# A change to a kernel

A Trainium2 kernel in raw Bass. Each change is traced through the code before it is run; then its result is given, and at the end why.

## The inputs

From the reference program:

~~~python
kernel_name = 'mk_gnn_preln_d4_gnn_r8_22ed6f'
~~~

The reference program's inputs, by name, type and shape:

~~~text
x: float32 [6250, 64]
src: int32 [200000]
dst: int32 [200000]
edge_attr_16: float32 [200000, 16]
edge_attr_8: float32 [200000, 8]
edge_weight: float32 [200000]
L0_gnn_W: float32 [3, 64, 64]
L0_gnn_b: float32 [3, 64]
L1_gnn_W1: float32 [64, 80]
L1_gnn_W2: float32 [64, 64]
L1_gnn_att_l: float32 [64]
L1_gnn_att_r: float32 [64]
L1_gnn_bias: float32 [64]
L1_gnn_ln_gamma: float32 [64]
L1_gnn_ln_beta: float32 [64]
L2_gnn_W1: float32 [136, 64]
L2_gnn_b1: float32 [64]
L2_gnn_W2: float32 [64, 64]
L2_gnn_b2: float32 [64]
L3_gnn_W: float32 [64, 64]
L3_gnn_attn_l: float32 [64]
L3_gnn_attn_r: float32 [64]
L3_gnn_bias: float32 [64]
~~~

## The kernel

This version passes the check below. Parts that the changes do not touch are left out, as marked.

~~~python
import math
from contextlib import ExitStack
import numpy as np
import concourse.bass as bass
from concourse import mybir
F32 = mybir.dt.float32
I32 = mybir.dt.int32
BF16 = mybir.dt.bfloat16
ALU = mybir.AluOpType
ACT = mybir.ActivationFunctionType
AX = mybir.AxisListType
P = 128
N_NODES = 6250
N_EDGES = 200000
D = 64
LAYERS = 3
D16, D8 = 16, 8
T = -(-N_NODES // P)
TP = -(-T // 4) * 4
# ... lines 20 to 25 stand in the diff
CA = 4
BODY_A = 8
NGR = KC // 2
NCH = NGR // BODY
NG = -(-(-(-N_EDGES // GE) + T - 1) // BODY) * BODY
PLACED = [2, 3, 5, 9, 15, 15]
ACT_BINS = 28
NS = 2 * 1024
SCHED = 7
SCHED_A = 4
PAY = 32
NO_DST = 8192
W_AT, SRC_AT, DST_AT, E16_AT, E8_AT = 0, 1, 2, 3, 19
ROW = D + 1
NGA = KC // CA
NA = -(-(-(-N_EDGES // (CA * P)) + T - 1) // BODY_A) * BODY_A
ITER_A = NA // BODY_A
RING_A = 8
PEELED_A = 9
RING = 4
COLS = RING * 2 * BODY
ITER = NG // BODY
PASSES = 6
PIECE = BODY
AHEAD = 5
ON_CHIP = 4
ON_CHIP_E = 2
RING_E = 7
SLOTS = 8
TILES_A_STEP = 4
STEPS_N = TP // 4
PAD_TILES = TP - T
NO_SCORE = -2.0 ** 60
BIG = 2.0 ** 100
START = 2.0 ** 90
MAX_NORM = 1.0 - 0.004
ATANH_MAX = math.atanh(MAX_NORM)
LN_EPS = 1e-5
assert 7 * KC <= CA * NA + 2 * NG + BODY * 2 * D8 + COLS * ROW and RING_A * 2 * BODY * ROW <= COLS * ROW + 2 * TP * D + TP * ROW
assert STEPS_N % 2 == 1 and KC % (2 * BODY) == 0 and NCH % RING == 1
assert NCH * BODY_A == NGA and (NCH - PEELED_A) % RING_A == 0 and NA - NGA <= RING_A * BODY_A - 2 * BODY_A
assert P * SCHED_A >= NA + BODY_A and NGA < 512 and ITER_A == NCH + 6
assert NG - NGR <= RING * BODY - BODY and NG - NGR >= T - 1
assert max(PLACED) * 2 * SLAB <= 512 and sum(PLACED) * 2 * SLAB == KC and KC % (2 * SLAB) == 0
assert NS * P >= N_EDGES and P * SCHED >= NG + BODY and P * SCHED >= NGR + 2 * BODY
C_ID, C_TRI, C_IOTA, C_ONE, C_BIN, C_GRP = 0, P, 2 * P, 3 * P, 4 * P, 4 * P + NB
C_GRP_A = C_GRP + SCHED
C_PAD = C_GRP_A + SCHED_A
C_MID = C_PAD + PAD_TILES
C_ROW = C_MID + NB
C_ALL = C_ROW + 1
B_GCN, B_BIAS, B_GAMMA, B_BETA, B_B1, B_B2, B_BIAS3 = 0, 3, 4, 5, 6, 7, 8
N_ROWS = 9
N_SMALL = 40
def need(eng, sem, value):
    if isinstance(value, int) and value <= 0:
        return
    eng.wait_ge(sem, value)
class Own:
    def __init__(self, eng, sem):
        self.eng, self.sem, self.n = eng, sem, 0
    def wait(self):
        need(self.eng, self.sem, self.n)
    def count(self, instruction):
        instruction.then_inc(self.sem, 1)
        self.n = self.n + 1
def build(nc, d, out):
    with ExitStack() as ctx:
        def sb(name, shape, dt=F32):
            return ctx.enter_context(nc.sbuf_tensor(name, shape, dt))
        def sem(name):
            return ctx.enter_context(nc.semaphore(name))
        X = sb("X", [P, TP, D])
        MASK_END, SRCI_END = CA * NA, CA * NA + 2 * NG
        G_START = SRCI_END + BODY * 2 * D8
        UZ_START = G_START + COLS * ROW
        Y_START = UZ_START + 2 * TP * D
        area = sb("area", [P, Y_START + TP * ROW])
        UZ = area[:, UZ_START:Y_START].rearrange("p (h t c) -> p h t c", h=2, c=D)
        U, Z = UZ[:, 0, :, :], UZ[:, 1, :, :]
# ... lines 106 to 121 left out
        SRC = sb("SRC", [P, KC + 2 * BODY], I32)
        EAV = sb("EAV", [P, CA * NA])
        DLA = sb("DLA", [P, CA * NA])
        bucket, mask, signs, rank, dst_raw, pos, pos_hi = (area[:, i * KC:(i + 1) * KC] for i in range(7))
# ... lines 126 to 134 left out
        slab = y_flat[:, 0:2 * SLAB * PAY].rearrange("p (h s c) -> p h s c", h=2, c=PAY)
        slab_pos = sb("slab_pos", [P, 2, SLAB], I32)
# ... lines 137 to 187 left out
        OH = sb("OH", [P, 8, 2, P])
        OHB = sb("OHB", [P, 8, 2, P], BF16)
        OH_A = OH[:, :, :, :].rearrange("p q s c -> p (q s c)").rearrange("p (q s c) -> p q s c", q=4, s=CA)
        OHB_A = OHB[:, :, :, :].rearrange("p q s c -> p (q s c)").rearrange("p (q s c) -> p q s c", q=4, s=CA)
        EL = sb("EL", [P, 8, CA])
        pair = sb("pair", [P, 8, 2])
        E8S = sb("E8S", [P, 8, P], BF16)
        small_ring = {n: sb("r_" + n, [P, 8]) for n in ("dm", "corr", "gm", "a1", "a2")}
        V = sb("V", [P, 4, 2, P])
        V_A = V[:, :, :, :].rearrange("p r s c -> p (r s c)").rearrange("p (r s c) -> p r s c", r=2, s=CA)
        RES = sb("RES", [P, LAG + NA + BODY_A])
        RESw = sb("RESw", [P, BODY_A + LAG])
        DLw = sb("DLw", [P, 2 * BODY])
        u_, w_, arg_ = (sb("e_" + n, [P, 8, CA]) for n in ("u", "w", "arg"))
        oh_flat = OH[:, :, :, :].rearrange("p q s c -> p (q s c)")
        H = oh_flat[:, 0:4 * 2 * D].rearrange("p (r s c) -> p r s c", s=2, c=D)
        RB = oh_flat[:, 8 * D:8 * D + 4 * 3 * ROW].bitcast(BF16).rearrange("p (r s k c) -> p r s k c", s=2, k=3, c=ROW)
        ZR = sb("ZR", [P, 4, 2, ROW])
        ZR_A = ZR[:, :, :, :].rearrange("p r s c -> p (r s c)").rearrange("p (r s c) -> p r s c", r=2, s=CA)
        v_flat = V[:, :, :, :].rearrange("p r s c -> p (r s c)")
        gid = v_flat[:, 0:NG]
        E8P = v_flat.bitcast(BF16).rearrange("p (g k c) -> p g k c", k=8, c=2 * D8)
        e8_flat = v_flat.bitcast(BF16).rearrange("p (g c) -> p g c", c=P)
        e8_rest = prod16
        we_f, we_rest = oh_flat[:, 0:P].rearrange("p (h c) -> p h c", h=2), oh_flat[:, P:2 * P]
        we_parts = oh_flat[:, 2 * P:4 * P].bitcast(BF16).rearrange("p (k c) -> p k c", c=P)
        we_low = oh_flat[:, 4 * P:4 * P + 2]
        E8T = sb("E8T", [P, 4, P], BF16)
        chosen = sb("chosen", [P, ON_CHIP])
        code = OHB[:, :, :, :].rearrange("p q s c -> p (q s c)")[:, 0:ON_CHIP * P]
        tile_rows = [t_.bitcast(BF16) if t_ is v_flat else t_ for t_ in
                     (OHT[:, :, :].rearrange("p r e -> p (r e)"), v_flat)]
        parts_e = [Z[:, :, :].rearrange("p t c -> p (t c)").bitcast(BF16)[:, 0:34 * 3 * D].rearrange("p (t k c) -> p t k c", k=3, c=D),
                   W[:, :].bitcast(BF16)[:, 0:(T - 34) * 3 * D].rearrange("p (t k c) -> p t k c", k=3, c=D)]
        chosen_e = chosen[:, 0:ON_CHIP_E]
        zr_flat = ZR[:, :, :, :].rearrange("p r s c -> p (r s c)").bitcast(BF16)
        oh_tail = oh_flat[:, 8 * D + 4 * 3 * ROW:8 * P * 2].bitcast(BF16)
        code_e = oh_tail[:, 0:ON_CHIP_E * P]
        odd_tiles = list(range(1, T, 2))
        even_tiles = list(range(0, T, 2))
        def tile_hot_e(t):
            r = t % RING_E
            if r < 4:
                return zr_flat[:, r * ON_CHIP_E * P:(r + 1) * ON_CHIP_E * P]
            return oh_tail[:, (r - 3) * ON_CHIP_E * P:(r - 2) * ON_CHIP_E * P]
        def table_part_e(t):
            return (parts_e[0][:, t, :, :] if t < 34 else parts_e[1][:, t - 34, :, :]).rearrange("p k c -> p (k c)")
        def tile_hot(t):
            at = t % SLOTS // 2 * (ON_CHIP * P)
            return tile_rows[t % 2][:, at:at + ON_CHIP * P]
        u_parts = U[:, :, :].rearrange("p t c -> p (t c)").bitcast(BF16).rearrange("p (k t c) -> p k t c", k=2, c=D)
        Z3 = [u_parts[:, 0, :, :], u_parts[:, 1, :, :],
              EAV[:, 0:TP * D // 2].bitcast(BF16).rearrange("p (t c) -> p t c", c=D)]
        bank = [ctx.enter_context(nc.psum_tensor(f"bank{i}", [P, 512], F32)) for i in range(8)]
        ps_x = [bank[0], bank[1]]
        ps_m = [bank[2], bank[7]]
        ps_e = [bank[3], bank[4]]
        ps_a = [bank[5], bank[6]]
        ps_tt = [bank[5], bank[0]]
        ps_ty = [bank[6], bank[1]]
        ps_code = bank[4]
        ps_rows = [bank[2], bank[3], bank[7], bank[0]]
        ps_code_e, ps_rows_e = bank[1], bank[0]
        packed = nc.dram_tensor("packed", (P, NS, PAY), F32).ap()
        e8_items = nc.dram_tensor("e8_items", (P, NG * 2 * D8), F32).ap()
        packed_rows = packed.rearrange("p s c -> (p s) c")
        packed_groups = packed.rearrange("p (g s) c -> p g s c", s=2)
        packed_groups_a = packed.rearrange("p (g s) c -> p g s c", s=CA)
        table = nc.dram_tensor("table", (P * TP, ROW), F32).ap()
        sched_d = nc.dram_tensor("sched_d", (2 * P * SCHED,), I32).ap()
        sched_ad = nc.dram_tensor("sched_ad", (P * SCHED_A,), I32).ap()
        s_const, s_w, s_x, s_dst = sem("s_const"), sem("s_w"), sem("s_x"), sem("s_dst")
        first_rows = sem("first_rows")
        s_gid, win_done = sem("s_gid"), sem("win_done")
        cleared, quads_made = sem("cleared"), sem("quads_made")
        e8_out = [sem("e8_out0"), sem("e8_out1")]
        e8_in, src_in, rows_here = sem("e8_in"), sem("src_in"), sem("rows_here")
        dve_done = sem("dve_done")
        counted, prefixes = sem("counted"), sem("prefixes")
        bucket_made, signs_summed = sem("bucket_made"), sem("signs_summed")
# ... lines 268 to 274 stand in the diff
        fn_arg, fn_res = sem("fn_arg"), sem("fn_res")
        mm_src, tr_ready = sem("mm_src"), sem("tr_ready")
        blocks_made = sem("blocks_made")
        ut_ready, y_ready, y_copied = sem("ut_ready"), sem("y_ready"), sem("y_copied")
        table_made, table_stored = sem("table_made"), sem("table_stored")
        idx_ready = [sem("idx_ready0"), sem("idx_ready1")]
        gathered = [[sem(f"gathered{h}_{q}") for q in range(BODY)] for h in (0, 1, 2)]
        taken_e, squared_e, tile_made_e, tile_ready_e = sem("taken_e"), sem("squared_e"), sem("tile_made_e"), sem("tile_ready_e")
        chosen_ready_e, code_spread_e, code_ready_e = sem("chosen_ready_e"), sem("code_spread_e"), sem("code_ready_e")
        tile_used_e = sem("tile_used_e")
        go = sem("go")
        oh_ready, el_ready, x_ready = sem("oh_ready"), sem("el_ready"), sem("x_ready")
        mt_ready, v_ready, of_edge = sem("mt_ready"), sem("v_ready"), sem("of_edge")
        a_done, b_done, e_done, h_done = sem("a_done"), sem("b_done"), sem("e_done"), sem("h_done")
        rest_done, split_done = sem("rest_done"), sem("split_done")
        dm_done = sem("dm_done")
        shift_ready, arg_ready, p_ready = sem("shift_ready"), sem("arg_ready"), sem("p_ready")
        zr_ready, agg_ready, acc_done = sem("zr_ready"), sem("agg_ready"), sem("acc_done")
        oht_ready, pre_ready, r_ready = sem("oht_ready"), sem("pre_ready"), sem("r_ready")
        out_made, out_stored = sem("out_made"), sem("out_stored")
        chosen_ready, code_spread, code_ready = sem("chosen_ready"), sem("code_spread"), sem("code_ready")
        tile_ready, tile_used = sem("tile_ready"), sem("tile_used")
        taken = [sem(f"taken{k}") for k in range(ON_CHIP // 2)]
        GCN, ATT, MLP = "gcn", "att", "mlp"
        PLAN = [(GCN, 0), (GCN, NG), (GCN, 2 * NG), (ATT, 0), (MLP, 0), (ATT, NA)]
        SLOPES = {3: 0.01, 5: 0.2}
        def n_items(n):
            return NA if PLAN[n][0] == ATT else NG
        ITEMS_BEFORE = [sum(n_items(m) for m in range(n)) for n in range(PASSES)]
        ROWS_BEFORE = [sum(NGA if PLAN[m][0] == ATT else NGR for m in range(n)) for n in range(PASSES + 1)]
        SHARED = {3: 0, 4: NA, 5: NA + NG}
        WINDOWS = {3: 0, 4: 2 * ITER_A + 1, 5: 2 * ITER_A + 1 + ITER}
        def fetched(n):
            return BODY - {GCN: ON_CHIP, MLP: ON_CHIP_E, ATT: 0}[PLAN[n][0]] // 2
        LANDS = [0, 0, 0, 1, 2, 1]
        def landed(n):
            return 32 * NCH * LANDS[:n].count(LANDS[n])
        def steps(eng, body, lag, on_chip=False):
            for u in range(BODY):
                body(u, 0, on_chip)
            if on_chip:
                with nc.Fori(1, NCH, engines=[eng.engine], hint_back_edge=True) as i:
                    body(None, i, True)
            with nc.Fori(NCH if on_chip else 1, ITER, engines=[eng.engine], hint_back_edge=True) as i:
                body(None, i, False)
            for u in range(lag):
                body(u, ITER, False)
        WORD_OF, FIRST_OF = range(2)
        TOP = T * 1024 + 1023
        def steps_a(eng, body, lag):
            for first in range(2):
                for u in range(BODY_A):
                    body(u, first)
            with nc.Fori(2, ITER_A, engines=[eng.engine], hint_back_edge=True) as i:
                body(None, i)
            for u in range(lag):
                body(u, ITER_A)
        class Tiles:
            def __init__(self, words, bits):
                self.words, self.bits = words, bits
            def __getitem__(self, at):
                return self.words[at] >> self.bits
        class Slots:
            def __init__(self, words):
                self.words = words
            def __getitem__(self, at):
                return self.words[at] & 63
        loads = [0]
        def values(eng, what, n, top):
            loads[0] += 1
            regs = [eng.alloc_register(f"v{loads[0]}_{j}") for j in range(n)]
            eng.load(regs, what)
            return [eng.snap(r, donate=True, min_val=0, max_val=top) for r in regs]
        def items_of(eng, row, i, back, top):
            return values(eng, sched[0:1, row, ds(i * BODY + (LAG - back), BODY + back)], BODY + back, top)
        def quads_of(eng, i):
            return values(eng, quads[0:1, ds(i * (BODY // 4), BODY // 4 + 1)], BODY // 4 + 1, NGR - 1)
        def need_rows(eng, n, quad, u, i):
            if u % 4 == 2 or (u == 0 and isinstance(i, int)):
                eng.wait_ge(rows_here, (quad[(u + 2) // 4 if u else 0] & 1023) + (ROWS_BEFORE[n] + 1))
        def ds(start, size):
            return slice(start, start + size) if isinstance(start, int) else bass.ds(start, size)
        block = ctx.enter_context(nc.Block())
        @block.sync
        def _(sp):
            sp.dma_start(const[:, :], d["constants"]).then_inc(s_const, 16)
            sp.dma_start(dst_raw, d["dst"]).then_inc(s_dst, 16)
            small_loads = [
                (rows[:, :, :], d["rows_b"]),
                (W1_1[:, :], d["w1_1"]), (att_l[:, :], d["att_l"]),
                (att3[:, :], d["att3"]),
            ]
            for h in range(2):
                at = slice(h * D, (h + 1) * D)
                small_loads += [
                    (W0T[at, :, :], d["w0t"]), (W0P[at, :, h, 0:D], d["w0t"]),
                    (W1_1s[:, h, :], d["w1_1"][:, 0:D]), (W3T[:, h, :], d["w3t"]),
                    (RW1[at, h, 0:D], d["w1_2t"]), (RW1[at, h, D + 1:D + 2], d["att_r"]),
                    (RW2[at, h, 0:D], d["w2_1"][0:D, :]), (RW2[at, h, D:2 * D], d["w2_1"][D:2 * D, :]),
                    (W2_2[at, h, :], d["w2_2"]), (RW3[at, h, 0:D], d["w3"]),
                ]
                for k in range(h * D8, P, 2 * D8):
                    small_loads.append((we_f[k:k + D8, h, :], d["w2_1"][2 * D:2 * D + D8, :]))
            sp.wait_ge(cleared, 1)
            for to, what in small_loads:
                sp.dma_start(to, what).then_inc(s_w, 16)
            sp.dma_start(gid, d["group_ids"]).then_inc(s_gid, 16)
            sp.dma_start(X[:, 0:T, :], d["x"]).then_inc(s_x, 16)
            sp.wait_ge(sched_made, 2)
            sp.dma_start(sched_d.rearrange("(r p j) -> p r j", p=P, j=SCHED), sched_i[:, :, :]).then_inc(sched_stored, 16)
            sp.wait_ge(sched_stored, 16)
            sp.dma_start(sched[0:1, :, LAG:LAG + P * SCHED],
                         sched_d.rearrange("(a r n) -> a r n", a=1, r=2)).then_inc(sched_loaded, 16)
            sp.dma_start(sched_ad.rearrange("(p j) -> p j", p=P), sched_ai[:, :]).then_inc(sched_stored, 16)
            sp.wait_ge(sched_stored, 32)
            sp.dma_start(sched_a[0:1, LAG:LAG + P * SCHED_A], sched_ad.rearrange("(a n) -> a n", a=1)).then_inc(sched_loaded, 16)
            sp.wait_ge(pos_made, 1)
            for h in range(2):
                sp.dma_start(slab[:, h, :, :], d["payload"][:, h * SLAB:(h + 1) * SLAB, :]).then_inc(slab_in[h], 16)
                sp.dma_start(slab_pos[:, h, :], pos[:, h * SLAB:(h + 1) * SLAB]).then_inc(slab_in[h], 16)
            for j in range(len(PLACED)):
# ... lines 396 to 402 stand in the diff
            for n in range(PASSES):
                sp.wait_ge(table_made, n + 1)
                sp.dma_start(table.rearrange("(p t) c -> p (t c)", p=P),
                             Y[:, :, :].rearrange("p t c -> p (t c)")).then_inc(table_stored, 16)
                def indices(i, h):
                    if n == 0:
                        sp.wait_ge(src_in, i * (16 * BODY) + 16 * BODY)
                    sp.dma_start(idx[:, h, :], SRC[:, ds(i * (2 * BODY) + BODY * h, BODY)]).then_inc(idx_ready[h], 16)
                def rows_of(i, last):
                    for h in range(2):
                        end = min(BODY // 2 * (h + 1), fetched(n))
                        for q in range(BODY // 2 * h, end):
                            sp.wait_ge(gathered[LANDS[n]][q], i * 32 + (landed(n) + 32))
                            if PLAN[n][0] != ATT or q % 2 == 1:
                                sp.sem_inc(rows_here, 1)
                        if not last:
                            indices(i + 1, h)
                    for q in range(fetched(n), BODY):
                        if PLAN[n][0] == GCN:
                            sp.wait_ge(taken[q - fetched(n)], i + (n * NCH + 1))
                        else:
                            sp.wait_ge(taken_e, i + 1)
                        sp.sem_inc(rows_here, 1)
                for h in range(2):
                    indices(0, h)
                with sp.Fori(0, NCH - 1) as i:
                    rows_of(i, False)
                rows_of(NCH - 1, True)
            sp.wait_ge(out_made, 1)
            full = N_NODES // P
            sp.dma_start(out[0:full * P, :].rearrange("(t p) c -> p t c", p=P), X[:, 0:full, :]).then_inc(out_stored, 16)
            sp.dma_start(out[full * P:N_NODES, :], X[0:N_NODES - full * P, full, :]).then_inc(out_stored, 16)
# ... lines 435 to 448 stand in the diff
                pool.wait_ge(table_stored, 16 * (n + 1))
                def gathers(i, slot):
                    for h in range(2):
                        pool.wait_ge(idx_ready[h], i * 16 + 16 * (n * NCH + 1))
                        for q in range(BODY // 2 * h, min(BODY // 2 * (h + 1), fetched(n))):
                            if kind != ATT:
# ... lines 455 to 460 stand in the diff
                                pool.indirect_dma_start(
                                    out=(GA if kind == ATT else G)[:, slot * 2 * BODY + 2 * q + c, :], out_offset=None, in_=table,
                                    in_offset=bass.IndirectOffsetOnAxis(ap=idx[:, h, j:j + 1], axis=0),
                                ).then_inc(gathered[LANDS[n]][q], 16)
                if kind == ATT:
                    for c in range(PEELED_A):
                        gathers(c, c % RING_A)
                    with pool.Fori(0, (NCH - PEELED_A) // RING_A) as i:
                        for k in range(RING_A):
                            gathers(i * RING_A + (PEELED_A + k), (PEELED_A + k) % RING_A)
                    continue
                gathers(0, 0)
                with pool.Fori(0, NCH // RING) as i:
                    for k in range(RING):
                        gathers(i * RING + (k + 1), (k + 1) % RING)
        @block.vector
        def _(v):
            own = Own(v, dve_done)
            asked = [0]
            mm_asked = [0]
            def ask(instruction):
                instruction.then_inc(fn_arg, 1)
                asked[0] += 1
                v.wait_ge(fn_res, asked[0])
            def nodes(tile):
                return tile[:, :]
            def wide(tile):
                return tile[:, :].unsqueeze(2).to_broadcast([P, TP, D])
            def row_of(r):
                return rows[:, r, :].unsqueeze(1).to_broadcast([P, TP, D])
            A, R = small["arg"], small["res"]
            def reduce64(to, what):
                own.wait()
                own.count(v.tensor_reduce(to, what, AX.X, ALU.add))
            def tt(to, a, b, op):
                own.wait()
                own.count(v.tensor_tensor(to, a, b, op))
            def ts(to, a, s1, s2, op0, op1=ALU.bypass):
                own.wait()
                own.count(v.tensor_scalar(to, a, s1, s2, op0, op1))
            def stt(to, a, s, b, op0, op1):
                own.wait()
                own.count(v.scalar_tensor_tensor(to, a, s, b, op0, op1))
            def recip(to, a):
                own.wait()
                own.count(v.reciprocal(to, a))
            def move(to, a):
                return v.tensor_scalar(to, a, 1.0, None, ALU.mult)
            for w in (W0P[:, :, :, :], RW1[:, :, :], RW2[:, :, :], W2_2[:, :, :], RW3[:, :, :]):
                own.count(v.memset(w, 0.0))
            own.wait()
            v.memset(we_f, 0.0).then_inc(cleared, 1)
            v.wait_ge(s_const, 16)
            own.count(v.memset(X[:, T:TP, :], 0.0))
            own.count(v.memset(sched[:, :, :], 0))
            own.count(v.memset(sched_a[:, :], 0))
            own.count(v.memset(rank, 0.0))
            own.count(v.tensor_copy(iota_b[:, :], iota))
            own.count(v.tensor_copy(ident_b[:, :], ident))
            v.wait_ge(s_dst, 16)
            own.count(v.tensor_scalar(pos_hi, dst_raw, 7, None, ALU.logical_shift_right))
            own.wait()
            v.tensor_scalar(bucket, pos_hi, float(T), None, ALU.min).then_inc(bucket_made, 1)
            v.wait_ge(bucket_made, 1)
            low = NB - ACT_BINS
            at0 = own.n
            with v.Fori(0, low) as b:
                own.n = b + at0
                own.wait()
                own.count(v.tensor_scalar(mask, bucket, bins[:, bass.ds(b, 1)], 0.0, ALU.is_equal, ALU.add,
                                          accum_out=cnt[:, bass.ds(b, 1)]))
            own.n = at0 + low
            v.wait_ge(signs_summed, ACT_BINS + 1)
            tt(cnt[:, low:NB], sums[:, low:NB], sums[:, low - 1:NB - 1], ALU.subtract)
            ts(cnt[:, low:NB], cnt[:, low:NB], 0.5, None, ALU.mult)
            own.wait()
            v.tensor_copy(tot[:, :], cnt[:, :]).then_inc(counted, 1)
            v.wait_ge(prefixes, 1)
            own.count(move(tot[:, :], ps_x[0][:, NB:2 * NB]))
            own.wait()
# ... lines 541 to 562 left out
            def item_words(ks, cum_of, bits, top, to):
                n_j = ks.shape[-1]
                by_tile = [P, n_j, T]
                before = before_flat[:, 0:n_j * T].rearrange("p (j t) -> p j t", t=T)
                f0, f1 = sched_f[:, 0, 0:n_j], sched_f[:, 1, 0:n_j]
                tt(before, cum_of[:, 0:T].unsqueeze(1).to_broadcast(by_tile), ks.unsqueeze(2).to_broadcast(by_tile), ALU.is_le)
                reduce64(f0, before)
                tt(before, before, extra[:, 0:T].unsqueeze(1).to_broadcast(by_tile), ALU.mult)
                reduce64(f1, before)
# ... lines 572 to 580 left out
            before = before_flat[:, 0:SCHED * T].rearrange("p (j t) -> p j t", t=T)
            tt(before, floors[:, 0:T].unsqueeze(1).to_broadcast(by_tile), groups.unsqueeze(2).to_broadcast(by_tile), ALU.is_lt)
            tt(before, before, extra[:, 0:T].unsqueeze(1).to_broadcast(by_tile), ALU.mult)
            reduce64(sched_f[:, 0, :], before)
# ... lines 585 to 589 left out
            for units in PLACED:
                c0, c1 = c1, c1 + units * 2 * SLAB
# ... lines 592 to 594 left out
                with v.Fori(0, NB) as b:
# ... lines 596 to 621 left out
            with v.Fori(0, T) as b:
# ... lines 623 to 716 left out
            def run_pass(n):
                kind, kb = PLAN[n]
# ... lines 719 to 735 left out
                def choose(i):
                    need(v, code_spread, i + n * (NCH + 1))
                    at = i * (2 * BODY) + (2 * BODY - ON_CHIP)
                    if n == 0:
                        v.wait_ge(src_in, i * (16 * BODY) + 16 * BODY)
                    move(chosen[:, :], SRC[:, ds(at, ON_CHIP)]).then_inc(chosen_ready, 1)
# ... lines 742 to 748 left out
                def take_rows(i):
                    v.wait_ge(tile_used, i * T + (n * NCH * T + T))
                    need(v, agg_ready, i * BODY + gb)
                    for k in range(ON_CHIP // 2):
                        q = BODY - ON_CHIP // 2 + k
# ... lines 754 to 797 left out
                def add_up(g, r, t):
# ... lines 799 to 801 left out
                    if kind == GCN:
# ... lines 803 to 806 left out
                lag = {GCN: 1, MLP: 7}[kind]
                def step(u, i, t, cols, quad, on_chip):
# ... lines 809 to 813 left out
                    if kind == MLP:
# ... lines 815 to 861 left out
                def windows(i):
                    if kind == GCN:
# ... lines 864 to 866 left out
                    if not last:
                        if kind == MLP:
# ... lines 869 to 871 left out
                def body(u, i, on_chip):
                    for u in range(BODY) if u is None else [u]:
                        if u == 0:
# ... lines 875 to 877 left out
                            if kind != MLP:
# ... lines 879 to 881 left out
                if kind == GCN:
                    choose(0)
                if kind == MLP:
                    choose_e(0)
                clear_sums()
                if n > 0:
# ... lines 888 to 896 left out
                    for lo, hi, on_chip in ((1, NCH, True), (NCH, ITER, False)):
                        with nc.Fori(lo, hi, engines=[v.engine], hint_back_edge=True) as i:
# ... lines 899 to 913 left out
                with v.Fori(1, ITER - AHEAD) as i:
# ... lines 915 to 918 left out
                with v.Fori(ITER - AHEAD, NCH) as i:
                    body(None, i, True)
                with v.Fori(NCH, ITER) as i:
# ... lines 922 to 1268 left out
        def _(a):
# ... lines 1270 to 1342 left out
            def mlp_pass(n):
# ... lines 1344 to 1370 left out
                def body(u, i, on_chip, last=False):
                    if u is None or u == 0:
                        body.quad = quads_of(a, i)
                    for u in range(BODY) if u is None else [u]:
                        if not isinstance(i, int) or 0 <= BODY * i + u - 1 < NG:
                            if u > 0:
                                need_rows(a, n, body.quad, u - 1, i)
                            transposed(i * BODY + (u - 1), (u - 1) % 8)
                        if u == 1 and not last:
                            load_e8(i + 1)
                        if on_chip:
                            if u < BODY - 1:
                                tiles(i, u + 1)
                            if u == BODY - 2:
                                codes(i + 1)
                            if u == BODY - 1:
                                tiles(i + 1, 0)
                a.wait_ge(quads_made, 1)
                for h in range(2):
                    a.wait_ge(e8_out[h], 16 * ITER)
                load_e8(0)
                codes(0)
                tiles(0, 0)
                for u in range(BODY):
                    body(u, 0, True)
                with nc.Fori(1, NCH, engines=[a.engine], hint_back_edge=True) as i:
                    body(None, i, True)
                with nc.Fori(NCH, ITER - 1, engines=[a.engine], hint_back_edge=True) as i:
                    body(None, i, False)
                for u in range(BODY):
                    body(u, ITER - 1, False, last=True)
                body(0, ITER, False, last=True)
            def code_made(n, i):
                a.wait_ge(code_spread, i + (n * (NCH + 1) + 1))
                need(a, tile_ready, i * T + n * NCH * T)
                a.activation(code, ps_code[:, 0:ON_CHIP * P], ACT.Identity, bias=own_row).then_inc(code_ready, 1)
            def codes(n):
                code_made(n, 0)
                with a.Fori(1, NCH + 1) as i:
                    code_made(n, i)
            def second_pass():
                half = BODY_A // 2
                def fetch(j):
                    group = values(a, sched_a[0:1, ds(j * BODY_A + LAG, BODY_A)], BODY_A, T * 512 + 511)
                    for h in range(2):
                        a.wait_ge(unpacked, j * 2 + (2 * ITER + h))
                        for k in range(half):
                            a.dma_start(pack_buf[h][:, CA * k:CA * k + CA, :],
                                        packed_groups_a[:, bass.ds(group[h * half + k] & 511, 1), :, :].rearrange(
                                            "p a s c -> p (a s) c")).then_inc(pack_in[h], 16)
                a.wait_ge(table_made, 2)
                fetch(0)
                code_made(1, 0)
                for j in range(1, 5):
                    fetch(j)
                code_made(1, 1)
                with a.Fori(1, NCH) as i:
                    fetch(i + 4)
                    code_made(1, i + 1)
                for j in range(NCH + 4, ITER_A):
                    fetch(j)
            def first_pass():
                half = BODY // 2
                def fetch(j):
                    group = items_of(a, WORD_OF, j, 0, TOP)
                    for h in range(2):
                        need(a, unpacked, j * 2 + h)
                        need(a, e8_out[h], j * 16)
                        for k in range(half):
                            a.dma_start(pack_buf[h][:, 2 * k:2 * k + 2, :],
                                        packed_groups[:, bass.ds(group[h * half + k] & 1023, 1), :, :].rearrange("p a s c -> p (a s) c")).then_inc(pack_in[h], 16)
                def store_e8(j):
                    for h in range(2):
                        a.wait_ge(pack_in[h], j * (16 * half) + 16 * half)
                        at = ds((j * 2 + h) * (half * 2 * D8), half * 2 * D8)
                        a.dma_start(e8_items[:, at].rearrange("p (s c) -> p s c", c=D8),
                                    pack_buf[h][:, :, E8_AT:E8_AT + D8]).then_inc(e8_out[h], 16)
                def to_groups(i):
                    first = items_of(a, FIRST_OF, i, 0, 2 * NG - 2)
                    need(a, src_in, i * (16 * BODY))
# ... lines 1451 to 1458 stand in the diff
                    store_e8(j)
                    if j < AHEAD:
                        fetch(j + 1)
                    if j == RING - 1:
                        to_groups(0)
                a.wait_ge(unpacked, 2 * AHEAD + 1)
                to_groups(1)
                code_made(0, 0)
                def each(i, fetching):
                    a.wait_ge(unpacked, (i + AHEAD) * 2 + 3)
                    if fetching:
                        fetch(i + AHEAD + 1)
                    to_groups(i + 2)
                    code_made(0, i + 1)
                    if fetching:
                        store_e8(i + AHEAD + 1)
                each(0, True)
                with a.Fori(1, ITER - AHEAD - 1) as i:
                    each(i, True)
                each(ITER - AHEAD - 1, False)
                for i in range(ITER - AHEAD, NCH):
                    to_groups_now = i + 2 <= NCH
                    if to_groups_now:
                        to_groups(i + 2)
                    code_made(0, i + 1)
            a.wait_ge(s_const, 16)
            a.wait_ge(bucket_made, 1)
            for j in range(ACT_BINS + 1):
                b = NB - ACT_BINS - 1 + j
                need(a, signs_summed, j - 1)
                a.activation(signs[:, j % 2, :], bucket, ACT.Sign, scale=-1.0, bias=mids[:, b:b + 1],
                             accum_out=sums[:, b:b + 1]).then_inc(signs_summed, 1)
            serve(ACT.Sqrt, hb_small["r"][:, :], hb_small["arg"][:, :])
            serve(ACT.Tanh, hb_small["t"][:, :], hb_small["norm"][:, :])
            nodes_fn(ACT.Sqrt)
            nodes_fn(ACT.Sqrt)
            for layer in range(LAYERS):
                if layer:
                    node_product(layer, ROW, rows_evicted(Y, U), {}, ACT.Relu)
                    serve(ACT.Sqrt, res3[:, :, :], args3[:, :, :])
                else:
                    node_product(0, ROW, rows_evicted(ACC, Z), {})
                    nodes_fn(ACT.Sqrt)
                nodes_fn(ACT.Tanh)
                nodes_fn(ACT.Sqrt)
                nodes_fn(ACT.Ln)
                if layer == 1:
                    second_pass()
                elif layer:
                    codes(layer)
                else:
                    a.wait_ge(sched_loaded, 32)
                    first_pass()
            serve(ACT.Sqrt, res3[:, 0:2, :], args3[:, 0:2, :])
            nodes_fn(ACT.Tanh)
            node_transposes(3, ACT.Relu)
            att_pass(3)
            nodes_fn(ACT.Sqrt)
            node_transposes(4, ACT.Relu)
            mlp_pass(4)
            node_transposes(5, ACT.Copy)
            node_transposes(6, ACT.Relu)
            att_pass(5)
        @block.tensor
        def _(pe):
            pe.wait_ge(s_const, 16)
            pe.wait_ge(counted, 1)
            pe.matmul(ps_x[0][:, 0:NB], tri, cnt[:, :], start=True, stop=True)
            pe.matmul(ps_x[0][:, NB:2 * NB], ones, cnt[:, :], start=True, stop=True).then_inc(prefixes, 1)
            pe.wait_ge(s_w, 16 * N_SMALL)
            pe.matmul(ps_x[1][:, 0:1], W1_1s[:, :, :].rearrange("p h c -> p (h c)"), att_l[:, :], start=True, stop=True)
            pe.matmul(ps_x[1][:, 8:8 + D16], att_l[:, :].to_broadcast([D, P]), W1_1[:, D:D + D16], start=True, stop=True)
            pe.matmul(ps_x[1][:, 32:34], W3T[:, :, :].rearrange("p h c -> p (h c)"), att3[:, :], start=True,
                      stop=True).then_inc(w_small, 1)
            def node_product(m, weight, n, source=U):
                def transposed(i, b):
                    need(pe, ut_ready, STEPS_N * m + i - 1)
                    for k in range(2):
                        pair = source[:, 4 * i + 2 * k:4 * i + 2 * k + 2, :].rearrange("p t c -> p (t c)")
                        o = pe.matmul(ps_tt[b][:, k * P:(k + 1) * P], pair, ident, start=True, stop=True)
# ... lines 1539 to 1557 left out
            def gcn_pass(n):
                def spread(i):
                    pe.wait_ge(chosen_ready, i + (n * (NCH + 1) + 1))
                    need(pe, code_ready, i + n * (NCH + 1))
                    for c in range(ON_CHIP):
# ... lines 1563 to 1565 left out
                def rows_from_table(i, u):
                    if u == 0:
                        for k in range(ON_CHIP // 2):
                            need(pe, taken[k], i + n * NCH)
                    for tile in range(u * TILES_A_STEP, min((u + 1) * TILES_A_STEP, T)):
                        pe.wait_ge(tile_ready, i * T + (n * NCH * T + tile + 1))
                        for c in range(ON_CHIP):
# ... lines 1573 to 1737 left out
def kernel(x, src, dst, edge_attr_16, edge_attr_8, edge_weight, L0_gnn_W, L0_gnn_b, L1_gnn_W1, L1_gnn_W2,
# ... lines 1739 to 1747 left out
    payload = np.zeros((P * KC, PAY), np.int32)
    payload[N_EDGES:, DST_AT] = NO_DST
    payload[N_EDGES:, SRC_AT] = T * P + np.arange(P * KC - N_EDGES) % (PAD_TILES * P)
# ... lines 1751 to 1758 left out
    arrays = {
        "constants": constants(),
        "group_ids": np.broadcast_to(np.arange(NG, dtype=np.float32), (P, NG)),
        "payload": payload.view(np.float32).reshape(P, KC, PAY),
        "dst": payload[:, DST_AT].reshape(P, KC),
# ... lines 1764 to 1772 left out
    d = {k: nc.dram_tensor("in_" + k, v.shape, mybir.dt.from_np(v.dtype), kind="ExternalInput").ap() for k, v in arrays.items()}
    out = nc.dram_tensor("out", (N_NODES, D), F32, kind="ExternalOutput").ap()
# ... lines 1775 to 1777 left out
~~~

## The check

Each version is built for the chip and then run in the instruction-level simulator with its race detector on. The run must end, and the outputs must be finite and agree with the reference within bounds. A version can fail by a data race, a semaphore race, a deadlock, NaN or inf, wrong values, a read of memory that it has not written, or a refusal by the build. The simulator fills memory that was never written with NaN and refuses most reads of bytes that still belong to an earlier tile.

## Change 1, to the kernel above

~~~diff
--- before.py
+++ after.py
@@ -20,6 +20,7 @@
 NB = T + 1
 KC = -(-N_EDGES // (P * 32)) * 32
 SLAB = 16
+LANES = 4
 GE = 2 * P
 BODY = 16
 LAG = 8
@@ -268,7 +269,7 @@
         sched_made, sched_stored, sched_loaded = sem("sched_made"), sem("sched_stored"), sem("sched_loaded")
         pos_made = sem("pos_made")
         slab_in = [sem("slab_in0"), sem("slab_in1")]
-        scattered = [sem("scattered0"), sem("scattered1")]
+        scattered = [sem(f"scattered{lane}") for lane in range(LANES)]
         pack_in = [sem("pack_in0"), sem("pack_in1")]
         unpacked = sem("unpacked")
         w_small = sem("w_small")
@@ -396,7 +397,8 @@
                 sp.wait_ge(pos_made, j + 1)
                 with sp.Fori(max(sum(PLACED[:j]), 1), sum(PLACED[:j + 1])) as i:
                     for h in range(2):
-                        sp.wait_ge(scattered[h], i * (16 * SLAB))
+                        for lane in range(LANES):
+                            sp.wait_ge(scattered[lane], i * (32 * SLAB // LANES) + 16 * SLAB // LANES * (h - 1))
                         at = i * (2 * SLAB) + h * SLAB
                         sp.dma_start(slab[:, h, :, :], d["payload"][:, bass.ds(at, SLAB), :]).then_inc(slab_in[h], 16)
                         sp.dma_start(slab_pos[:, h, :], pos[:, bass.ds(at, SLAB)]).then_inc(slab_in[h], 16)
@@ -435,14 +437,20 @@
             sp.wait_ge(out_stored, 32)
         @block.gpsimd
         def _(pool):
-            with pool.Fori(0, KC // (2 * SLAB)) as i:
+            def scatters(i):
                 for h in range(2):
                     pool.wait_ge(slab_in[h], i * 32 + 32)
                     pool.sem_inc(go, 1)
                     for c in range(SLAB):
+                        lane = c % LANES
+                        need(pool, scattered[lane], i * (2 * SLAB // LANES * 16) + (SLAB // LANES * h + c // LANES) * 16)
+                        pool.sem_inc(go, 1)
                         pool.indirect_dma_start(
                             out=packed_rows, out_offset=bass.IndirectOffsetOnAxis(ap=slab_pos[:, h, c:c + 1], axis=0),
-                            in_=slab[:, h, c, :], in_offset=None).then_inc(scattered[h], 16)
+                            in_=slab[:, h, c, :], in_offset=None).then_inc(scattered[c % LANES], 16)
+            scatters(0)
+            with pool.Fori(1, KC // (2 * SLAB)) as i:
+                scatters(i)
             for n, (kind, kb) in enumerate(PLAN):
                 used, before_n, each, late = {GCN: (agg_ready, ITEMS_BEFORE[n], 1, 0), ATT: (zr_ready, kb, 1, 0),
                                               MLP: (h_done, kb, 3, 2)}[kind]
@@ -455,6 +463,11 @@
                                 need(pool, used, i * (BODY * each) + ((before_n + q - BODY + 1) * each - late))
                             elif q % 2 == 0:
                                 need(pool, used, i * BODY_A + (before_n + q // 2 - 2 * BODY_A + 1))
+                            before = q - 2 if q >= 2 else q - 2 + fetched(n)
+                            alone = kind == GCN and ON_CHIP % 2 == 1 and before == fetched(n) - 1
+                            each_chunk = 16 if alone else 32
+                            need(pool, gathered[LANDS[n]][before],
+                                 i * each_chunk + (landed(n) * each_chunk // 32 + (each_chunk if q >= 2 else 0)))
                             pool.sem_inc(go, 1)
                             for c in range(2):
                                 j = 2 * q - BODY * h + c
@@ -1451,8 +1464,8 @@
                     for q in range(BODY):
                         a.dma_start(SRC[:, ds(i * (2 * BODY) + 2 * q, 2)],
                                     SRCI[:, bass.ds(first[q], 2)]).then_inc(src_in, 16)
-                for h in range(2):
-                    a.wait_ge(scattered[h], KC // (2 * SLAB) * 16 * SLAB)
+                for h in range(LANES):
+                    a.wait_ge(scattered[h], KC // LANES * 16)
                 a.wait_ge(first_rows, 1)
                 fetch(0)
                 for j in range(AHEAD + 1):
~~~

### Trace

1. The hunks in order.
 - `LANES = 4` is a new constant.
 - `scattered` goes from two semaphores (one per slab half) to four (one per lane).
 - SP's slab refill now waits on all four lanes with a new threshold.
 - Pool's scatter loop becomes `scatters(i)`. It gains a wait per scatter on `scattered[c % LANES]` and a `sem_inc(go, 1)`, with trip 0 peeled.
 - Pool's `gathers` gains a wait on `gathered[LANDS[n]][before]` ahead of each pair of gathers.
 - ScalarE's `first_pass` waits on four lanes instead of two halves.
 - No tile, bank or shape changes.

2. Constants by hand.
 - KC = 49·32 = 1568, so there are 49 scatter trips.
 - T = 49, NGR = 784, NCH = 49, NG = 832.
 - `fetched(n)` is 16 − 2 = 14 for GCN, 16 − 1 = 15 for MLP and 16 for ATT.
 - `landed(n)` for n = 0..5 is 0, 1568, 3136, 0, 0, 1568.

3. Scatter counts per lane.
 - SLAB is 16, so each half has c = 0..15 and each lane takes four scatters per half, eight per trip.
 - Each scatter adds 16, which makes 64 per half and 128 per trip.
 - After 49 trips a lane holds 6272. ScalarE's `KC // LANES * 16` is 392·16 = 6272, which agrees and is reachable.

4. Pool's new wait, `i * (2 * SLAB // LANES * 16) + (SLAB // LANES * h + c // LANES) * 16`.
 - The first factor is 2·16//4·16 = 128.
 - Trip 0, h = 0, c = 0..3 gives the integer 0, which `need` skips. c = 4 gives 16, the completion of c = 0. c = 15 gives 48.
 - h = 1, c = 0 gives 64, all of lane 0's first half.
 - Trip 25, h = 1, c = 9 gives 3200 + 6·16 = 3296. Lane 1 has then issued 25·8 + 4 + 2 = 206 scatters, and 206·16 = 3296.
 - Last trip, h = 1, c = 15 gives 6144 + 112 = 6256, and its own completion makes 6272.
 - Each wait asks for exactly what this queue has already issued on that lane, so it cannot block for ever.

5. Could two scatters in flight share a lane and fill each other's count? The Trainium skill's DMA page warns that a semaphore shared by DMAs in flight can pass a threshold before the earlier one has landed. Here the k-th scatter of a lane is issued only after 16·k has arrived, so at most one per lane is outstanding. A multiple of 16 therefore means that exactly that many scatters have landed.

6. SP's refill, `i * (32 * SLAB // LANES) + 16 * SLAB // LANES * (h - 1)`.
 - Precedence from left to right gives 128·i + 64·(h − 1).
 - Trip 1, h = 0 asks 64 on every lane: the four h = 0 scatters of trip 0 that read `slab[:, 0]` and `slab_pos[:, 0]`. h = 1 asks 128: all of trip 0.
 - Trip 25 asks 3136 and 3200. Trip 48 asks 6080 and 6144.
 - All 16 readers of a half are split over the four lanes, and all four are waited on, so no reader is left out. SP starts at trip 1, so the value is never below 64.

7. Is there a cycle between SP and Pool? SP's h = 0 refill for trip i needs h = 0 of trip i − 1 scattered. Pool reaches that once `slab_in[0]` is at 32·i, from the refill before. The h = 1 refill for i needs trip i − 1's h = 1 scatters, whose slab SP loaded in its previous trip. Pool's h = 0 scatters of trip i also wait on lanes of h = 1 of trip i − 1, already issued. No cycle exists.

8. `slab_in[h]` keeps its threshold `i * 32 + 32`. Two DMAs of 16 fill it per trip, and the next two are issued only after the readers of that half are done. With i = 0 peeled this is the integer 32. The Fori from 1 to 49 plus the peeled call makes 49 trips, as before.

9. Gathers: `before = q - 2 if q >= 2 else q - 2 + fetched(n)`.
 - GCN, q = 0 and 1: before is 12 and 13. MLP: 13 and 14. ATT: 14 and 15. All are below `fetched(n)`, so every waited semaphore is one that this pass increments.
 - `alone` needs `ON_CHIP % 2 == 1`. ON_CHIP is 4, so it is false and `each_chunk` is 32, the two gathers of a q.

10. Gather values.
 - Pass 0, chunk 0, q = 0 gives the integer 0, skipped. q = 2 gives 32 on `gathered[0][0]`, incremented by the two gathers just issued.
 - Chunk 1, q = 0 gives 32 on `gathered[0][12]`, issued in chunk 0.
 - Pass 1, chunk 0, q = 0 gives 1568 on `[0][12]`, which is 49 chunks of 32.
 - Pass 1, last chunk 48, q = 13 gives 1536 + 1568 + 32 = 3136 on `[0][11]`, its final value for that pass.
 - Pass 5, chunk 0, q = 1 gives 1568 on `[1][15]`, left by pass 3. Pass 4 starts at 0 on set 2.
 - Each count is the full sum of what Pool has issued on that semaphore, so partial completions of two pairs cannot meet it.

11. Could the added gather wait make a loop with consumers? It waits on DMA completions only, and they depend on no consumer once issued. The earlier `used` and `idx_ready` waits keep their order and values. SP's wait `i * 32 + (landed(n) + 32)` is unaffected: chunk i + 1 of a q still needs `idx_ready[h]`, which SP issues after waiting on that half in chunk i.

12. Names and legality. `scatters` and `gathers` use only closures called in the same iteration, and `before` does not clash with `before_n`. The waits and `go` increments are sequencer work on Pool. No printed line waits on `go`. Two extra semaphores leave the printed list below the 256 on the core, of which some are reserved.

13. Slab's storage is `y_flat`, apparently the Y rows that DVE later overwrites. The line ordering that write after the last scatter is left out. A hidden wait on `scattered[h]` with the old total 49·256 = 12544 would hang, since a lane stops at 6272. Every printed use is converted, and no printed line shows such a wait.

14. Weighing. Scatter and gather counts close on first, middle and last trips. The riskiest new access is SP overwriting a slab half under four independent lanes, closed by `for lane in range(LANES): sp.wait_ge(...)` at 128·i + 64·(h − 1). The remaining doubt is the unprinted reuse of the slab's bytes. The forecast is that the run ends with correct values.

Verdict before the run: it passes the check (chance of passing: 86 in 100).

### Result

The version passed the check.

## Why change 1 passed

A near version failed with a semaphore race:

~~~text
SemaphoreRace: Pool (I-907) waits for semaphore $125 scattered0 >= 16, which can be met by Pool (I-892) (incremented it to 16) and also by Pool (I-901) (incremented it to 64): on hardware the wait may pass after either.
~~~

From that version to this one:

~~~diff
--- before.py
+++ after.py
@@ -21,4 +21,5 @@
 KC = -(-N_EDGES // (P * 32)) * 32
 SLAB = 16
+LANES = 4
 GE = 2 * P
 BODY = 16
@@ -269,5 +270,5 @@
         pos_made = sem("pos_made")
         slab_in = [sem("slab_in0"), sem("slab_in1")]
-        scattered = [sem("scattered0"), sem("scattered1")]
+        scattered = [sem(f"scattered{lane}") for lane in range(LANES)]
         pack_in = [sem("pack_in0"), sem("pack_in1")]
         unpacked = sem("unpacked")
@@ -397,5 +398,6 @@
                 with sp.Fori(max(sum(PLACED[:j]), 1), sum(PLACED[:j + 1])) as i:
                     for h in range(2):
-                        sp.wait_ge(scattered[h], i * (16 * SLAB))
+                        for lane in range(LANES):
+                            sp.wait_ge(scattered[lane], i * (32 * SLAB // LANES) + 16 * SLAB // LANES * (h - 1))
                         at = i * (2 * SLAB) + h * SLAB
                         sp.dma_start(slab[:, h, :, :], d["payload"][:, bass.ds(at, SLAB), :]).then_inc(slab_in[h], 16)
@@ -436,15 +438,18 @@
         @block.gpsimd
         def _(pool):
-            with pool.Fori(0, KC // (2 * SLAB)) as i:
+            def scatters(i):
                 for h in range(2):
                     pool.wait_ge(slab_in[h], i * 32 + 32)
                     pool.sem_inc(go, 1)
                     for c in range(SLAB):
-                        if c > 3:
-                            pool.wait_ge(scattered[h], i * (16 * SLAB) + 16 * (c - 3))
-                            pool.sem_inc(go, 1)
+                        lane = c % LANES
+                        need(pool, scattered[lane], i * (2 * SLAB // LANES * 16) + (SLAB // LANES * h + c // LANES) * 16)
+                        pool.sem_inc(go, 1)
                         pool.indirect_dma_start(
                             out=packed_rows, out_offset=bass.IndirectOffsetOnAxis(ap=slab_pos[:, h, c:c + 1], axis=0),
-                            in_=slab[:, h, c, :], in_offset=None).then_inc(scattered[h], 16)
+                            in_=slab[:, h, c, :], in_offset=None).then_inc(scattered[c % LANES], 16)
+            scatters(0)
+            with pool.Fori(1, KC // (2 * SLAB)) as i:
+                scatters(i)
             for n, (kind, kb) in enumerate(PLAN):
                 used, before_n, each, late = {GCN: (agg_ready, ITEMS_BEFORE[n], 1, 0), ATT: (zr_ready, kb, 1, 0),
@@ -1460,6 +1465,6 @@
                         a.dma_start(SRC[:, ds(i * (2 * BODY) + 2 * q, 2)],
                                     SRCI[:, bass.ds(first[q], 2)]).then_inc(src_in, 16)
-                for h in range(2):
-                    a.wait_ge(scattered[h], KC // (2 * SLAB) * 16 * SLAB)
+                for h in range(LANES):
+                    a.wait_ge(scattered[h], KC // LANES * 16)
                 a.wait_ge(first_rows, 1)
                 fetch(0)
~~~

The rule, from the message: a wait must not be satisfiable by an increment that it did not count and that is ordered neither after the wait nor after the increments that it counted. The DMA page gives the reason: DMAs in flight that share a semaphore can fill each other's count.

The place most likely to break is Pool's new wait between scatters. The near version put all 16 scatters of a half on `scattered[h]` and at `c > 3` waited for `16 * (c - 3)`. At `c` = 4 that is 16, with the scatters of `c` = 0 to 3 all possibly in flight. The message's I-892 (to 16) and I-901 (to 64) are likely `c` = 0 and `c` = 3, and I-907 the wait at `c` = 4.

Here `scattered[c % LANES]` and `need(pool, scattered[lane], ...)` leave one scatter outstanding per lane. Its k-th scatter, counted from 0, is issued only after 16·k has arrived, so each threshold has one possible last increment, and up to four scatters, one per lane, can still be in flight.

The other waits follow: SP asks 128·i + 64·(h − 1) on every lane, and ScalarE asks 6272, the full 392·16.

The passing kernel before the change also shared one semaphore among 16 scatters. It was protected because its waits asked only for totals of everything then issued on that semaphore, 256·i and 12544.

Whether the near version would corrupt data on a chip was not run.

The trace in hindsight. The forecast was right. Step 5 decided it: "at most one per lane is outstanding", which is what the near version lacked. Steps 3, 4 and 6 recount to 6272, 3296 and 6256, and 3136 and 3200. The gather values in step 10 also hold.

Step 12 did not count the semaphores and relied on an estimate, and step 13 rested on left-out lines about reuse of the slab's bytes and any unprinted wait on `scattered`. The pass settles, for the simulator, that no such wait hangs and that no race was reported there.

To carry over. When waits are added between DMAs that share a semaphore, check that every increment of that semaphore that a threshold does not count is ordered after the wait or after the increments that it counts; if several may be in flight, one semaphore per lane with one outstanding DMA makes the count unambiguous.
